# A change to a kernel

A Trainium2 kernel in Tile for eight cores. Each change is traced through the code before it is run; then its result is given, and at the end why.

## The inputs

From the reference program:

~~~python
kernel_name = 'mk_vit_tower_postln_d1_tok_img768_r4_0e045a'
~~~

The reference program's inputs, by name, type and shape, before any split over the cores:

~~~text
x: bfloat16 [64, 3, 224, 224]
L0_tok_W: bfloat16 [192, 768]
L0_attn_log_slope: bfloat16 [12]
L0_attn_Wq: bfloat16 [192, 192]
L0_attn_Wk: bfloat16 [192, 192]
L0_attn_Wv: bfloat16 [192, 192]
L0_attn_Wo: bfloat16 [192, 192]
L0_attn_Wg1: bfloat16 [192, 16]
L0_attn_Wg2: bfloat16 [16, 192]
L0_attn_ln_w: bfloat16 [192]
L0_attn_ln_b: bfloat16 [192]
L0_ffn_slots: bfloat16 [64, 192]
L0_ffn_scale: bfloat16 [64]
L0_ffn_fc1_weight: bfloat16 [64, 192, 768]
L0_ffn_fc1_bias: bfloat16 [64, 768]
L0_ffn_fc2_weight: bfloat16 [64, 768, 192]
L0_ffn_fc2_bias: bfloat16 [64, 192]
L0_ffn_norm_weight: bfloat16 [192]
~~~

## The kernel

This version passes the check below. Parts that the changes do not touch are left out, as marked.

~~~python
import concourse.bass as bass
import concourse.tile as tile
from concourse import mybir
from concourse.masks import make_identity
BF = mybir.dt.bfloat16
F32 = mybir.dt.float32
ALU = mybir.AluOpType
ACT = mybir.ActivationFunctionType
AX = mybir.AxisListType
ET = mybir.EngineType
NB = 8
N = 196
D = 192
# ... lines 14 to 29 stand in the diff
        "x": (ax, None, None, None),
        "L0_ffn_fc1_weight": (ax, None, None),
        "L0_ffn_fc1_bias": (ax, None),
        "L0_ffn_fc2_weight": (ax, None, None),
        "L0_ffn_fc2_bias": (ax, None),
    }
def kernel(tc: tile.TileContext, ins: dict, outs: list) -> None:
    nc = tc.nc
    ins = {k: v[(slice(None),) * len(v.shape)] for k, v in ins.items()}
    x = ins["x"]
    Wtok, lsl = ins["L0_tok_W"], ins["L0_attn_log_slope"]
    Wq, Wk, Wv, Wo = (ins["L0_attn_W" + c] for c in "qkvo")
    Wg1, Wg2 = ins["L0_attn_Wg1"], ins["L0_attn_Wg2"]
    lnw, lnb = ins["L0_attn_ln_w"], ins["L0_attn_ln_b"]
    slots, slscale = ins["L0_ffn_slots"], ins["L0_ffn_scale"]
    W1, b1 = ins["L0_ffn_fc1_weight"], ins["L0_ffn_fc1_bias"]
    W2, b2 = ins["L0_ffn_fc2_weight"], ins["L0_ffn_fc2_bias"]
    nw = ins["L0_ffn_norm_weight"]
    out = outs[0][(slice(None),) * 3]
    mm = nc.tensor.matmul
    from contextlib import ExitStack
    with ExitStack() as es:
        cst = es.enter_context(tc.tile_pool(name="cst", bufs=1))
        wk = es.enter_context(tc.tile_pool(name="wk", bufs=2))
        sm = es.enter_context(tc.tile_pool(name="sm", bufs=4))
        att_stack = ExitStack()
        at = att_stack.enter_context(tc.tile_pool(name="at", bufs=2))
        psF = es.enter_context(tc.tile_pool(name="psF", bufs=3, space=bass.MemoryType.PSUM))
        psE = es.enter_context(tc.tile_pool(name="psE", bufs=4, space=bass.MemoryType.PSUM))
        psA = es.enter_context(tc.tile_pool(name="psA", bufs=1, space=bass.MemoryType.PSUM))
# ... lines 60 to 62 left out
        nc.scalar.dma_start(out=lsb[:], in_=lsl.unsqueeze(0).broadcast_to([128, 12]))
        xs = []
        def load_x(u):
            t = at.tile([128, 14, 224], BF, name="xs", bufs=3)
            xs.append(t)
            for b in range(2):
                nc.sync.dma_start(out=t[64 * b + 48:64 * b + 64].rearrange("p a b -> p (a b)"),
                                  in_=x[2 * u + b, 0].rearrange("a b -> (a b)")[0:16 * 3136].rearrange("(p f) -> p f", p=16))
                for c in range(3):
                    nc.sync.dma_start(out=t[64 * b + 16 * c:64 * b + 16 * c + 16],
                                      in_=x[2 * u + b, c].rearrange("(nh p) w -> p nh w", p=16))
# ... lines 74 to 88 left out
        es.enter_context(tc.manual_schedule(engines={ET.PE, ET.Activation, ET.DVE, ET.Pool}))
# ... lines 90 to 96 left out
        pexp = cst.tile([TP, 8], F32, name="pexp")
        wT = cst.tile([128, 16, D], BF, name="wT")
# ... lines 99 to 105 left out
        ident = cst.tile([128, 128], BF, name="ident")
# ... lines 107 to 125 left out
        dec = cst.tile([128, 12, N], BF, name="dec")
# ... lines 127 to 131 left out
        hm = cst.tile([128, 2], F32, name="hm")
# ... lines 133 to 141 left out
        dex = decay_exps()
        next(dex)
        for p4 in range(4):
            pt = psF.tile([112, 4, D], BF, name="pf")
# ... lines 146 to 162 left out
        def gate_setup():
            pg = psF.tile([16, 2, 96], BF, name="pf")
            for h in range(2):
                nc.tensor.transpose(pg[:, h], wg1n[:, h], ident[0:96, 0:96])
            wg1T = cst.tile([16, 256], BF, name="wg1T")
            pgv = pg[:].rearrange("g h i -> g (h i)")
            nc.vector.tensor_copy(out=wg1T[:, 0:192], in_=pgv)
            nc.vector.tensor_copy(out=wg1T[:, 192:256], in_=pgv[:, 128:192])
            pg2 = psF.tile([128, 2, D], F32, name="pf")
            mm(pg2[:, 0], wg1T[:, 0:128], wg2n[:], start=True, stop=True)
            mm(pg2[:, 1], wg1T[:, 128:256], wg2n[:], start=True, stop=True)
            pad_weight(nc.vector, 2, pg2[:, 0], pg2[0:64, 1], pg2[64:128, 1])
        dec1 = cst.tile([M1, 4, 3, 2, M1], BF, name="dec1")
        def decay_setup():
            for q in range(3):
                nc.gpsimd.affine_select(out=dec[:, 4 * q:4 * q + 4], in_=dec[:, 4 * q:4 * q + 4], pattern=[[0, 4], [1, N]],
                                        compare_op=ALU.is_ge, fill=0.0, base=0, channel_multiplier=-1)
            dv = dec[0:M1, :, 0:M1].rearrange("m (g r) n -> m g r n", r=2)
            nc.vector.tensor_copy(out=dec1[:, :, 0], in_=dv[:, 0:4])
            nc.vector.tensor_copy(out=dec1[:, :, 1], in_=dec1[:, :, 0])
            for g in range(0, 4, 2):
                nc.vector.tensor_copy(out=dec1[:, g:g + 2, 2], in_=dv[:, 4:6])
        wo0 = cst.tile([128, 2, D], BF, name="wo0")
        def wo_setup():
            mo = cst.tile([128, 2], F32, name="mo")
            nc.vector.tensor_reduce(out=mo[:, 0:1], in_=wn0[:, 3], axis=AX.X, op=ALU.add)
            nc.vector.tensor_reduce(out=mo[0:64, 1:2], in_=wn1[:, 3], axis=AX.X, op=ALU.add)
            nc.vector.tensor_scalar(out=mo[:, 0:1], in0=mo[:, 0:1], scalar1=1.0 / D, scalar2=None, op0=ALU.mult)
            nc.vector.tensor_scalar(out=mo[0:64, 1:2], in0=mo[0:64, 1:2], scalar1=1.0 / D, scalar2=None, op0=ALU.mult)
            nc.vector.tensor_scalar(out=wo0[:, 0], in0=wn0[:, 3], scalar1=mo[:, 0:1], scalar2=0.5, op0=ALU.subtract, op1=ALU.mult)
            nc.vector.tensor_scalar(out=wot[0:64, 0, 0], in0=wn1[:, 3], scalar1=mo[0:64, 1:2], scalar2=0.5, op0=ALU.subtract, op1=ALU.mult)
            nc.vector.tensor_copy(out=wot[64:128, 0, 1], in_=wot[0:64, 0, 0])
            nc.vector.tensor_tensor(out=wo0[:, 1], in0=wo0[:, 0], in1=lnwb[:], op=ALU.mult)
            nc.vector.tensor_tensor(out=wot[0:64, 1, 0], in0=wot[0:64, 0, 0], in1=lnwb[0:64], op=ALU.mult)
            nc.vector.tensor_copy(out=wot[64:128, 1, 1], in_=wot[0:64, 1, 0])
# ... lines 198 to 200 left out
        b2b = cst.tile([32, 8, D], BF, name="b2b")
        def late_loads():
            nc.gpsimd.dma_start(out=nwb[:], in_=nw.unsqueeze(0).broadcast_to([TP, D]))
            nc.gpsimd.dma_start(out=sln[:], in_=slots[:, :])
            nc.gpsimd.dma_start(out=slsc[:], in_=slscale.unsqueeze(1))
            nc.gpsimd.dma_start(out=b2b[:].rearrange("p a b -> p (a b)"),
                                in_=b2.rearrange("a b -> (a b)").unsqueeze(0).broadcast_to([32, 8 * D]))
            for p in range(NP):
                nc.gpsimd.memset(yrecv[p][96:97], 1.0)
        def slot_setup():
            slf = cst.tile([64, D], F32, name="slf")
            sq = cst.tile([64, 1], F32, name="sq")
            nc.scalar.activation(out=slf[:], in_=sln[:], func=ACT.Square, accum_out=sq[:])
            yield
            nc.vector.tensor_scalar(out=sq[:], in0=sq[:], scalar1=1e-10, scalar2=None, op0=ALU.max)
            nc.gpsimd.tensor_tensor(out=sq[:], in0=sq[:], in1=pexp[0:64, 0:1], op=ALU.pow)
            yield
            slr = cst.tile([64, 1], F32, name="slr")
            nc.vector.tensor_tensor(out=slr[:], in0=sq[:], in1=slsc[:], op=ALU.mult)
            slb = cst.tile([64, 256], BF, name="slb")
            nc.vector.tensor_scalar(out=slb[:, 0:192], in0=sln[:], scalar1=slr[:], scalar2=None, op0=ALU.mult)
            nc.vector.tensor_copy(out=slb[:, 192:256], in_=slb[:, 128:192])
            yield
            psl = psF.tile([128, 2, 64], BF, name="pf")
            nc.tensor.transpose(psl[:, 0], slb[:, 0:128], ident[0:64, 0:64])
            nc.tensor.transpose(psl[:, 1], slb[:, 128:256], ident[0:64, 0:64])
            yield
            nc.scalar.copy(out=sl0[:, 64:128], in_=psl[:, 0])
            nc.scalar.copy(out=slbd[0:64, 0:64], in_=psl[0:64, 1])
            nc.scalar.copy(out=slbd[64:128, 64:128], in_=psl[64:128, 1])
            yield
        h1 = cst.tile([TP, NB, 2, D], BF, name="h1")
        cwT = cst.tile([64, NB, 2, TP], BF, name="cwT")
        rsum = cst.tile([TP, NB * 2], F32, name="rsum")
        NP = 2
        BP = NB // NP
        ysend = [cst.tile([96, 8, 2, 8, BP], BF, name=f"ysend{p}") for p in range(NP)]
        yrecv = [cst.tile([97, 8, 2, 8, BP], BF, name=f"yrecv{p}") for p in range(NP)]
        y2s = [cst.tile([8 * BP, 8, D], BF, name=f"y2s{p}") for p in range(NP)]
        y2r = [cst.tile([64, BP, D], BF, name=f"y2r{p}") for p in range(NP)]
        fin = cst.tile([TP, NB, 2, D], BF, name="fin")
# ... lines 242 to 247 stand in the diff
                mm(p0[:, b], wp[:, i, 0:128], hT0[:, b], start=True, stop=False)
                mm(p0[:, b], wp[:, i, 128 + 128 * b:256 + 128 * b], hT1[:], start=False, stop=True)
            p1 = psF.tile([128, N], F32, name="pf")
            mm(p1[:], wp[:, i, 448:576], hT0[:, 0], start=True, stop=False)
            mm(p1[:], wp[:, i, 384:512], hT0[:, 1], start=False, stop=False)
# ... lines 253 to 258 stand in the diff
            for lo, hi, outs_ in ((0, 128, [hT0[:, 0], hT0[:, 1]]), (128, 192, [hT1[0:64], hT1[64:128]])):
                ph = [psF.tile([128, N], F32, name="pf") for _ in range(2)]
                for p2 in range(16):
                    for b in range(2):
# ... lines 263 to 291 stand in the diff
            for b in range(2):
# ... lines 293 to 323 stand in the diff
            pts = [None] * 16
            og = at.tile([128, 3, N], BF, name="og")
            pos = [None] * 3
            def energy(i):
                g = i % 4
                r = slice(32 * g, 32 * g + 32)
# ... lines 330 to 350 stand in the diff
                    for g in range(4):
                        pr = g if quad < 2 else 4 + g % 2
                        b = quad if quad < 2 else g // 2
# ... lines 354 to 395 stand in the diff
                pa = psF.tile([TP, 2, D], F32, name="pf")
                for j in range(2):
# ... lines 398 to 561 stand in the diff
            def second(l2):
                po = psF.tile([nr, 2, D], F32, name="pf")
# ... lines 564 to 571 stand in the diff
                    for c in range(6):
# ... lines 573 to 592 stand in the diff
            pfs = []
            for b in range(2):
                bb = 2 * u + b
                pi, bi = divmod(bb, BP)
                pf = psF.tile([TP, 2, D], F32, name="pf")
# ... lines 598 to 669 stand in the diff
~~~

## The check

Each version is built for the chip and then run in the instruction-level simulator with its race detector on. The run must end, and the outputs must be finite and agree with the reference within bounds. A version can fail by a data race, a semaphore race, a deadlock, NaN or inf, wrong values, a read of memory that it has not written, or a refusal by the build. The simulator fills memory that was never written with NaN and refuses most reads of bytes that still belong to an earlier tile. Tile gives a tile its slot at its first write; tiles of one tag take their slots in the order in which the code first writes them, while other ready work may be reordered; a deadlock over slots is found when the kernel is built. The race detector takes semaphore waits and drains, with what follows from them, as order. Queue order serves between TensorE's matmuls and transposes, except in the row-tile case below; on another engine it does not order a compute instruction's write after an earlier compute instruction's read, whatever the distance. It also counts as data races, when nothing orders them, two engines on one PSUM bank and 32-partition quadrant, reads included; two matmuls from different row tiles of one tiling mode into one bank and quadrant; and two Pool instructions in which different Q7 cores both read or both write the same 16 partitions, the cores being counted from each operand's start partition. A wait on an engine's compute instruction covers its earlier compute instructions. Most reads of SBUF or PSUM bytes last written under another tensor's name are refused, padding included.

## Change 1, to the kernel above

~~~diff
--- before.py
+++ after.py
@@ -14,16 +14,82 @@
 M0, M1 = 128, 68
 TP = 98
 NU = NB // 2
-def weave(*items):
-    live = [[g, n, 0] for g, n in items]
-    while live:
-        it = min(live, key=lambda v: (v[2] + 0.5) / v[1])
-        it[2] += 1
-        if next(it[0], "end") == "end":
-            live.remove(it)
-def chain(*gens):
-    for g in gens:
-        yield from g
+class Planner:
+    def __init__(self, nslots):
+        self.free = {"PE": 0.0, "DVE": 0.0, "ACT": 0.0, "POOL": 0.0}
+        self.slots = [0.0] * nslots
+        self.held = 0
+        self.events = {}
+        self.ready = 0.0
+        self.end = 0.0
+        self.last = None
+        self.chained = True
+    def take(self, n):
+        self.slots.sort()
+        self.slots = self.slots[n:]
+    def release(self, n=1):
+        self.slots += [self.end + 0.1] * n
+    def rec(self, eng, cost):
+        start = max(self.free[eng], self.ready)
+        if self.chained and self.last not in (None, eng):
+            start = max(start, self.end + 0.15)
+        self.free[eng] = start + cost
+        self.end = max(self.end, start + cost)
+        self.last = eng
+    def delay(self, t):
+        self.end += t
+    def done(self, name):
+        self.events[name] = self.end
+    def run(self, gens):
+        live = []
+        now = max(self.free.values())
+        for prio, g, chained in gens:
+            live.append([prio, g, chained, now, next(g)])
+        while live:
+            best = None
+            for it in live:
+                eng, n, ev = it[4]
+                if ev is not None and ev not in self.events:
+                    continue
+                if n > len(self.slots):
+                    continue
+                t = max(it[3], self.free[eng], self.events.get(ev, 0.0))
+                if n:
+                    t = max(t, sorted(self.slots)[n - 1])
+                it.append(t)
+                if best is None or t < best[5] - 0.06 or (t < best[5] + 0.06 and it[0] < best[0]):
+                    best = it
+            assert best is not None, [(i[0], i[4]) for i in live]
+            self.ready = max(best[3], self.events.get(best[4][2], 0.0))
+            t = best[5]
+            for it in live:
+                del it[5:]
+            self.take(best[4][1])
+            self.chained = best[2]
+            self.last = None
+            self.end = t
+            nxt = next(best[1], None)
+            if nxt is None:
+                live.remove(best)
+                continue
+            best[4] = nxt
+            best[3] = self.end + 0.15 if best[2] else self.ready
+class Costed:
+    def __init__(self, planner, eng, name, fixed, per, special):
+        self.p, self.e, self.n, self.f, self.c, self.s = planner, eng, name, fixed, per, special
+    def __getattr__(self, op):
+        fn = getattr(self.e, op)
+        def call(*a, **k):
+            size = 0
+            for key in ("out", "in_", "in0"):
+                if key in k:
+                    m = 1
+                    for d in k[key].shape[1:]:
+                        m *= d
+                    size = max(size, m)
+            self.p.rec(self.n, self.s(op, k, size, self.f + self.c * size))
+            return fn(*a, **k)
+        return call
 def input_shard_spec():
     ax = ("core_a", "core_b", "hbm")
     return {
@@ -242,6 +308,20 @@
         allf = []
         state = {}
         s192 = float(D) ** -0.5
+        P = Planner(3)
+        V = Costed(P, nc.vector, "DVE", 0.08, 0.00104, lambda op, k, n, c: c)
+        S = Costed(P, nc.scalar, "ACT", 0.14, 0.00083, lambda op, k, n, c: c + (0.1 if "accum_out" in k else 0))
+        G = Costed(P, nc.gpsimd, "POOL", 0.18, 0.0011,
+                   lambda op, k, n, c: 0.3 + 0.165 * n if k.get("op") == ALU.pow else c + (0.1 if n == 192 else 0))
+        def mm(o, lhsT, rhs, share=1.0, **k):
+            n = 1
+            for d in o.shape[1:]:
+                n *= d
+            P.rec("PE", max(0.025, n * 0.0005) * share)
+            nc.tensor.matmul(o, lhsT, rhs, **k)
+        def tr(o, i, idn):
+            P.rec("PE", 0.06)
+            nc.tensor.transpose(o, i, idn)
         def proj(i, hT0, hT1):
             p0 = psF.tile([128, 2, N], F32, name="pf")
             for b in range(2):
@@ -253,6 +333,7 @@
             mm(p1[:], wp[:, i, 576:704], hT1[:], start=False, stop=True)
             return p0, p1
         def stage_f(u):
+            yield "PE", 2, f"E{u - 2}" if u >= 2 else None
             xt = xs[u]
             hT0 = at.tile([128, 2, N], BF, name="hT0")
             hT1 = at.tile([128, N], BF, name="hT1")
@@ -263,29 +344,38 @@
                         r = slice(64 * b, 64 * b + 64)
                         rhs = xt[r].rearrange("k nh (nw q) -> k nh nw q", q=16)[:, :, :, p2]
                         o = slice(0, 128) if hi == 128 else slice(64 * b, 64 * b + 64)
-                        mm(ph[b][o].rearrange("k (nh nw) -> k nh nw", nw=14), wT[r, p2, lo:hi], rhs,
+                        mm(ph[b][o].rearrange("k (nh nw) -> k nh nw", nw=14), wT[r, p2, lo:hi], rhs, share=0.5,
                            start=p2 == 0, stop=p2 == 15)
-                    if p2 % 8 == 7:
-                        yield
+                    if p2 == 7:
+                        yield "PE", 0, None
+                yield ("ACT" if u else "DVE"), 0, None
                 for b in range(2):
                     o = slice(0, 128) if hi == 128 else slice(64 * b, 64 * b + 64)
-                    (nc.scalar.copy if u else nc.vector.tensor_copy)(out=outs_[b], in_=ph[b][o])
-            yield
+                    (S.copy if u else V.tensor_copy)(out=outs_[b], in_=ph[b][o])
+                P.release(2)
+                yield "PE", 2, None
             p0, p1 = proj(0, hT0, hT1)
-            yield
+            yield "ACT", 0, None
             qr = at.tile([128, 3, N], BF, name="qr")
             q = at.tile([128, 2, 3, N], BF, name="q")
-            nc.scalar.activation(out=qr[:, 0:2], in_=p0[:], func=ACT.Silu)
-            nc.scalar.activation(out=qr[:, 2], in_=p1[:], func=ACT.Silu)
+            S.activation(out=qr[:, 0:2], in_=p0[:], func=ACT.Silu)
+            S.activation(out=qr[:, 2], in_=p1[:], func=ACT.Silu)
+            P.release(2)
+            yield ("POOL" if u else "DVE"), 0, None
+            eng = G if u else V
+            for par in range(2):
+                eng.tensor_scalar(out=q[:, par], in0=qr[:], scalar1=hm[:, par:par + 1], scalar2=0.0,
+                                  op0=ALU.mult, op1=ALU.add)
+            yield "PE", 2, None
             p0, p1 = proj(1, hT0, hT1)
-            yield
-            for par in range(2):
-                eng = nc.gpsimd if u else nc.vector
-                eng.tensor_scalar(out=q[:, par], in0=qr[:], scalar1=hm[:, par:par + 1], scalar2=0.0,
-                                        op0=ALU.mult, op1=ALU.add)
+            yield "ACT", 0, None
             k = at.tile([128, 3, N], BF, name="k")
-            nc.scalar.activation(out=k[:, 0:2], in_=p0[:], func=ACT.Silu)
-            nc.scalar.activation(out=k[:, 2], in_=p1[:], func=ACT.Silu)
+            S.activation(out=k[:, 0:2], in_=p0[:], func=ACT.Silu)
+            S.activation(out=k[:, 2], in_=p1[:], func=ACT.Silu)
+            P.release(2)
+            state[u] = [q, k, None, None]
+            P.done(f"Q{u}")
+            yield "PE", 2, None
             va, vb = vz[u % 2]
             pv0 = psF.tile([128, 2, D], F32, name="pf")
             pv1 = psF.tile([M1, 2, D], F32, name="pf")
@@ -293,31 +383,39 @@
                 for t, lo, hi in ((pv0, 0, M0), (pv1, M0, N)):
                     mm(t[:, b], hT0[:, b, lo:hi], wn0[:, 2], start=True, stop=False)
                     mm(t[:, b], hT1[:, lo:hi], wvp[:, b], start=False, stop=True)
-            yield
-            yield
+            yield "ACT", 0, None
             for t, vt, mp in ((pv0, va, M0), (pv1, vb, M1)):
                 for par in range(2):
-                    nc.scalar.activation(
+                    S.activation(
                         out=vt[:, :, :, par, 16 * par:16 * par + 16].rearrange("m b p d -> m (b p) d"),
                         in_=t[:].rearrange("m b (p r d) -> m (b p) r d", r=2, d=16)[:, :, par],
                         func=ACT.Silu)
+            P.release(2)
+            yield "PE", 2, None
             p0, p1 = proj(2, hT0, hT1)
-            yield
+            yield "ACT", 0, None
             g = at.tile([128, 3, N], BF, name="g")
-            nc.scalar.activation(out=g[:, 0:2], in_=p0[:], func=ACT.Tanh, scale=0.5)
-            nc.scalar.activation(out=g[:, 2], in_=p1[:], func=ACT.Tanh, scale=0.5)
+            S.activation(out=g[:, 0:2], in_=p0[:], func=ACT.Tanh, scale=0.5)
+            S.activation(out=g[:, 2], in_=p1[:], func=ACT.Tanh, scale=0.5)
+            P.release(2)
+            state[u][2] = g
+            P.done(f"G{u}")
             hb = at.tile([TP, 4, D], BF, name="hb", bufs=3)
-            state[u] = (q, k, g, hb)
-            for b in range(2):
+            state[u][3] = hb
+            for b in range(2):
+                yield "PE", 1, None
                 phh = psF.tile([TP, 2, D], F32, name="pf")
                 for j in range(2):
                     mm(phh[:, j], onesr[:], lnbr[:], start=True, stop=False)
                     mm(phh[:, j, 0:128], hT0[:, b, j::2], ident[:], start=False, stop=False)
                     mm(phh[:, j, 128:192], hT1[:, j::2], ident[:, 64 * b:64 * b + 64], start=False, stop=True)
-                yield
-                nc.scalar.copy(out=hb[:, 2 * b:2 * b + 2], in_=phh[:])
+                yield "ACT", 0, None
+                S.copy(out=hb[:, 2 * b:2 * b + 2], in_=phh[:])
+                P.release(1)
+            P.done(f"F{u}")
         def stage_e(u):
-            q, k, g_, hb = state[u]
+            yield "PE", 0, f"Q{u}"
+            q, k = state[u][:2]
             va, vb = vz[u % 2]
             Ed1 = at.tile([M1, 4, 3, 2, M1], BF, name="Ed1")
             Ed0 = [None] * 3
@@ -330,21 +428,21 @@
                 if i < 4:
                     pts[i] = pt = psE.tile([M1, 3, 2, M1], F32, name="pe")
                     for k_ in range(3):
-                        mm(pt[:, k_], k[r, k_, M0:N], q[r, :, k_, M0:N], start=True, stop=True)
+                        mm(pt[:, k_], k[r, k_, M0:N], q[r, :, k_, M0:N], share=0.6, start=True, stop=True)
                 else:
                     quad = i // 4 - 1
                     pts[i] = pt = psE.tile([128, 2, N], F32, name="pe")
-                    mm(pt[:], k[r, quad, 0:M0], q[r, :, quad, :], start=True, stop=True)
+                    mm(pt[:], k[r, quad, 0:M0], q[r, :, quad, :], share=0.6, start=True, stop=True)
             def decayed(i):
                 g = i % 4
                 if i < 4:
-                    nc.vector.tensor_tensor(out=Ed1[:, g], in0=pts[i][:], in1=dec1[:, g], op=ALU.mult)
+                    V.tensor_tensor(out=Ed1[:, g], in0=pts[i][:], in1=dec1[:, g], op=ALU.mult)
                     return
                 quad = i // 4 - 1
                 if g == 0:
                     Ed0[quad] = at.tile([128, 4, 2, N], BF, name="Ed0", bufs=3)
                 hh = 2 * g if quad < 2 else 2 * (4 + g % 2)
-                nc.vector.tensor_tensor(out=Ed0[quad][:, g], in0=pts[i][:], in1=dec[:, hh:hh + 2], op=ALU.mult)
+                V.tensor_tensor(out=Ed0[quad][:, g], in0=pts[i][:], in1=dec[:, hh:hh + 2], op=ALU.mult)
             def values(quad):
                 pos[quad] = po = psA.tile([128, N], F32, name="po")
                 for step in range(4):
@@ -354,42 +452,51 @@
                         o = po[32 * g:32 * g + 32]
                         par = step % 2
                         if step < 2:
-                            mm(o, va[:, b, pr, par], Ed0[quad][:, g, par], start=step == 0, stop=False,
+                            mm(o, va[:, b, pr, par], Ed0[quad][:, g, par], share=0.3, start=step == 0, stop=False,
                                tile_position=(0, 32 * g))
                         else:
-                            mm(o[:, M0:N], vb[:, b, pr, par], Ed1[:, g, quad, par], start=False, stop=step == 3,
+                            mm(o[:, M0:N], vb[:, b, pr, par], Ed1[:, g, quad, par], share=0.3, start=False, stop=step == 3,
                                tile_position=(0, 32 * g))
             def gated(quad):
-                nc.vector.scalar_tensor_tensor(out=og[:, quad], in0=g_[:, quad], scalar=1.0, in1=pos[quad][:],
-                                               op0=ALU.add, op1=ALU.mult)
+                V.scalar_tensor_tensor(out=og[:, quad], in0=state[u][2][:, quad], scalar=1.0, in1=pos[quad][:],
+                                       op0=ALU.add, op1=ALU.mult)
             for i in range(4):
                 energy(i)
-            yield
             for i in range(16):
+                yield "DVE", 0, f"G{u}" if i == 9 else None
                 decayed(i)
                 if i % 2 and i + 4 < 16:
                     energy(i + 3)
                     energy(i + 4)
                 if i in (8, 12):
                     values(i // 4 - 2)
-                if i in (9, 13):
+                if i in (10, 14):
                     gated(i // 4 - 2)
-                yield
             values(2)
-            yield
-            gated(2)
-            state[u] = (og, hb)
+            yield "DVE", 0, None
+            P.delay(0.5)
+            state[u].append(og)
+            P.done(f"V{u}")
+            def last():
+                gated(2)
+                P.done(f"E{u}")
+            state[u].append(last)
         def stats(sx, sx2, n):
             mn = sm.tile([TP, n], F32, name=f"mn{n}")
             vr = sm.tile([TP, n], F32, name=f"vr{n}")
-            nc.vector.tensor_scalar(out=mn[:], in0=sx, scalar1=-1.0 / D, scalar2=None, op0=ALU.mult)
+            V.tensor_scalar(out=mn[:], in0=sx, scalar1=-1.0 / D, scalar2=None, op0=ALU.mult)
             yield mn, vr
-            nc.vector.tensor_tensor(out=vr[:], in0=mn[:], in1=mn[:], op=ALU.mult)
+            V.tensor_tensor(out=vr[:], in0=mn[:], in1=mn[:], op=ALU.mult)
             yield mn, vr
-            nc.vector.scalar_tensor_tensor(out=vr[:], in0=vr[:], scalar=-1.0, in1=sx2, op0=ALU.mult, op1=ALU.add)
+            V.scalar_tensor_tensor(out=vr[:], in0=vr[:], scalar=-1.0, in1=sx2, op0=ALU.mult, op1=ALU.add)
             yield mn, vr
+        def square(src, acc, scale=1.0):
+            junk = wk.tile([TP, D], BF, name="junk", bufs=3)
+            S.activation(out=junk[:], in_=src, func=ACT.Square, scale=scale, accum_out=acc)
         def stage_b(u):
-            og, hb = state[u]
+            yield "DVE", 0, f"V{u}"
+            hb, og, last = state[u][3:6]
+            last()
             sa = sm.tile([TP, 4], F32, name="sa")
             rs = sm.tile([TP, 4], F32, name="rs")
             def oproj(v, b):
@@ -398,164 +505,186 @@
                     mm(pa[:, j], og[:, b, j::2], wo0[:, v], start=True, stop=False)
                     mm(pa[:, j], og[:, 2, j::2], wot[:, v, b], start=False, stop=True)
                 return pa
-            def square(src, acc, scale=1.0):
-                junk = wk.tile([TP, D], BF, name="junk", bufs=3)
-                nc.scalar.activation(out=junk[:], in_=src, func=ACT.Square, scale=scale, accum_out=acc)
-            pa = oproj(0, 0)
-            yield
-            pb = oproj(0, 1)
-            for j in range(2):
-                square(pa[:, j], sa[:, j:j + 1], s192)
-            yield
-            for j in range(2):
-                square(pb[:, j], sa[:, 2 + j:3 + j], s192)
-            yield
-            nc.vector.tensor_scalar(out=sa[:], in0=sa[:], scalar1=1e-5, scalar2=None, op0=ALU.add)
-            nc.gpsimd.tensor_tensor(out=rs[:], in0=sa[:], in1=pexp[:, 0:4], op=ALU.pow)
-            pws = [oproj(1, 0), oproj(1, 1)]
-            yield
-            yield
+            for b in range(2):
+                yield "PE", 1, None
+                pa = oproj(0, b)
+                yield "ACT", 0, None
+                for j in range(2):
+                    square(pa[:, j], sa[:, 2 * b + j:2 * b + j + 1], s192)
+                P.release(1)
+            yield "DVE", 0, None
+            V.tensor_scalar(out=sa[:], in0=sa[:], scalar1=1e-5, scalar2=None, op0=ALU.add)
+            yield "POOL", 0, None
+            G.tensor_tensor(out=rs[:], in0=sa[:], in1=pexp[:, 0:4], op=ALU.pow)
             xr = at.tile([TP, 4, D], BF, name="xr")
             sx = sm.tile([TP, 4], F32, name="sx")
             sx2 = sm.tile([TP, 4], F32, name="sx2")
-            for i in range(4):
-                nc.vector.scalar_tensor_tensor(out=xr[:, i], in0=pws[i // 2][:, i % 2], scalar=rs[:, i:i + 1], in1=hb[:, i],
-                                               op0=ALU.mult, op1=ALU.add, accum_out=sx[:, i:i + 1])
-                square(xr[:, i], sx2[:, i:i + 1], s192)
-                if i % 2:
-                    yield
-            yield
+            for b in range(2):
+                yield "PE", 1, f"F{u}"
+                pw = oproj(1, b)
+                yield "DVE", 0, None
+                for j in range(2):
+                    i = 2 * b + j
+                    V.scalar_tensor_tensor(out=xr[:, i], in0=pw[:, j], scalar=rs[:, i:i + 1], in1=hb[:, i],
+                                           op0=ALU.mult, op1=ALU.add, accum_out=sx[:, i:i + 1])
+                P.release(1)
+                yield "ACT", 0, None
+                for j in range(2):
+                    square(xr[:, 2 * b + j], sx2[:, 2 * b + j:2 * b + j + 1], s192)
+            yield "DVE", 0, None
             for mn, vr in stats(sx[:], sx2[:], 4):
-                yield
+                yield "DVE", 0, None
             rc = sm.tile([TP, 8], F32, name="rc")
             rr = sm.tile([TP, 8], F32, name="rr")
             iv = sm.tile([TP, 4], F32, name="iv")
-            nc.vector.tensor_scalar(out=rc[:, 0:4], in0=vr[:], scalar1=1e-5, scalar2=None, op0=ALU.add)
-            nc.gpsimd.tensor_tensor(out=rr[:, 0:4], in0=rc[:, 0:4], in1=pexp[:, 0:4], op=ALU.pow)
-            yield
-            nc.vector.reciprocal(out=iv[:], in_=rc[:, 0:4])
-            yield
-            nc.vector.tensor_tensor(out=iv[:], in0=iv[:], in1=vr[:], op=ALU.mult)
-            yield
-            nc.vector.tensor_scalar(out=rc[:, 4:8], in0=iv[:], scalar1=1e-5, scalar2=None, op0=ALU.add)
-            r = rr[:, 4:8]
+            V.tensor_scalar(out=rc[:, 0:4], in0=vr[:], scalar1=1e-5, scalar2=None, op0=ALU.add)
+            yield "POOL", 0, None
+            G.tensor_tensor(out=rr[:, 0:4], in0=rc[:, 0:4], in1=pexp[:, 0:4], op=ALU.pow)
+            V.reciprocal(out=iv[:], in_=rc[:, 0:4])
+            yield "DVE", 0, None
             nbm = sm.tile([TP, 4], F32, name="nbm")
-            nc.vector.tensor_tensor(out=nbm[:], in0=mn[:], in1=rr[:, 0:4], op=ALU.mult)
+            V.tensor_tensor(out=nbm[:], in0=mn[:], in1=rr[:, 0:4], op=ALU.mult)
+            V.tensor_tensor(out=iv[:], in0=iv[:], in1=vr[:], op=ALU.mult)
             hu = h1[:, 2 * u:2 * u + 2].rearrange("t b j d -> t (b j) d")
             hw = wk.tile([TP, 4, D], BF, name="hw", bufs=4)
             ss = sm.tile([TP, 4], F32, name="ss")
-            for i in range(4):
-                nc.gpsimd.tensor_scalar(out=hu[:, i], in0=xr[:, i], scalar1=rr[:, i:i + 1], scalar2=nbm[:, i:i + 1],
-                                        op0=ALU.mult, op1=ALU.add)
-            nc.gpsimd.tensor_tensor(out=r, in0=rc[:, 4:8], in1=pexp[:, 4:8], op=ALU.pow)
-            yield
-            yield
+            r = rr[:, 4:8]
             nwv = nwb[:].unsqueeze(1).broadcast_to([TP, 2, D])
             for b in range(2):
-                yield
-                nc.vector.tensor_tensor(out=hw[:, 2 * b:2 * b + 2], in0=hu[:, 2 * b:2 * b + 2], in1=nwv, op=ALU.mult)
+                yield "POOL", 0, None
+                for i in (2 * b, 2 * b + 1):
+                    G.tensor_scalar(out=hu[:, i], in0=xr[:, i], scalar1=rr[:, i:i + 1], scalar2=nbm[:, i:i + 1],
+                                    op0=ALU.mult, op1=ALU.add)
+                yield "DVE", 0, None
+                if b == 0:
+                    V.tensor_scalar(out=rc[:, 4:8], in0=iv[:], scalar1=1e-5, scalar2=None, op0=ALU.add)
+                V.tensor_tensor(out=hw[:, 2 * b:2 * b + 2], in0=hu[:, 2 * b:2 * b + 2], in1=nwv, op=ALU.mult)
+                yield "ACT", 0, None
                 for i in (2 * b, 2 * b + 1):
                     square(hw[:, i], ss[:, i:i + 1])
-            yield
-            yield
+                if b == 0:
+                    G.tensor_tensor(out=r, in0=rc[:, 4:8], in1=pexp[:, 4:8], op=ALU.pow)
+            yield "DVE", 0, None
             c = sm.tile([TP, 4], F32, name="c")
-            nc.vector.tensor_tensor(out=c[:], in0=ss[:], in1=r, op=ALU.mult)
-            yield
-            nc.vector.tensor_tensor(out=c[:], in0=c[:], in1=r, op=ALU.mult)
-            yield
-            nc.vector.tensor_scalar(out=c[:], in0=c[:], scalar1=1e-10, scalar2=None, op0=ALU.max)
-            nc.gpsimd.tensor_tensor(out=c[:], in0=c[:], in1=pexp[:, 0:4], op=ALU.pow)
-            yield
-            yield
-            yield
-            nc.vector.tensor_tensor(out=c[:], in0=c[:], in1=r, op=ALU.mult)
-            yield
+            V.tensor_tensor(out=c[:], in0=ss[:], in1=r, op=ALU.mult)
+            yield "DVE", 0, None
+            V.tensor_tensor(out=c[:], in0=c[:], in1=r, op=ALU.mult)
+            yield "DVE", 0, None
+            V.tensor_scalar(out=c[:], in0=c[:], scalar1=1e-10, scalar2=None, op0=ALU.max)
+            yield "POOL", 0, None
+            G.tensor_tensor(out=c[:], in0=c[:], in1=pexp[:, 0:4], op=ALU.pow)
+            yield "DVE", 0, None
+            V.tensor_tensor(out=c[:], in0=c[:], in1=r, op=ALU.mult)
+            yield "DVE", 0, None
             tk = at.tile([TP, 4, D], BF, name="tk")
             for i in range(4):
-                nc.vector.tensor_scalar(out=tk[:, i], in0=hw[:, i], scalar1=c[:, i:i + 1], scalar2=None, op0=ALU.mult)
+                V.tensor_scalar(out=tk[:, i], in0=hw[:, i], scalar1=c[:, i:i + 1], scalar2=None, op0=ALU.mult)
+            yield "PE", 2, None
             pt0 = psF.tile([128, 4, TP], BF, name="pf")
             pt1 = psF.tile([128, 2, TP], BF, name="pf")
             for i in range(4):
-                o = 64 * (i // 2)
-                nc.tensor.transpose(pt0[:, i], tk[:, i, 0:128], ident[0:TP, 0:TP])
+                tr(pt0[:, i], tk[:, i, 0:128], ident[0:TP, 0:TP])
             for i in range(4):
                 o = 64 * (i // 2)
-                nc.tensor.transpose(pt1[o:o + 64, i % 2], tk[:, i, 128:192], ident[0:TP, 0:TP])
-            yield
+                tr(pt1[o:o + 64, i % 2], tk[:, i, 128:192], ident[0:TP, 0:TP])
+            yield "ACT", 0, None
             tT0 = wk.tile([128, 4, TP], BF, name="tT0", bufs=4)
             tT1 = wk.tile([128, 2, TP], BF, name="tT1", bufs=4)
-            nc.scalar.copy(out=tT0[:], in_=pt0[:])
-            nc.scalar.copy(out=tT1[:], in_=pt1[:])
+            S.copy(out=tT0[:], in_=pt0[:])
+            S.copy(out=tT1[:], in_=pt1[:])
+            P.release(2)
             state[u] = (hw, rr, tT0, tT1)
-        def dispatch(u):
+            P.done(f"B{u}")
+        def dispatch(u, *evs):
+            for ev in evs:
+                yield "PE", 0, ev
+            yield "PE", 1, f"B{u}"
             hw, rr, tT0, tT1 = state[u]
             r = rr[:, 4:8]
             pl = psF.tile([128, 2, TP], F32, name="pf")
             mm(pl[:], sl0[:, 64:192], tT0[:, 0:2], start=True, stop=False)
             mm(pl[:], sl0[:, 0:128], tT0[:, 2:4], start=False, stop=False)
             mm(pl[:], slbd[:], tT1[:], start=False, stop=True)
-            yield
+            yield "DVE", 0, None
             mx = sm.tile([128, 1], F32, name="mx")
-            nc.vector.tensor_reduce(out=mx[:], in_=pl[:], axis=AX.XY, op=ALU.max, negate=True)
+            V.tensor_reduce(out=mx[:], in_=pl[:], axis=AX.XY, op=ALU.max, negate=True)
+            yield "ACT", 0, None
             ex = wk.tile([128, 2, TP], BF, name="ex")
             sme = sm.tile([128, 1], F32, name="sme")
-            nc.scalar.activation(out=ex[:], in_=pl[:], func=ACT.Exp, bias=mx[:], accum_out=sme[:])
-            yield
-            nc.vector.reciprocal(out=sme[:], in_=sme[:])
-            yield
-            nc.vector.tensor_scalar(out=ex[:], in0=ex[:], scalar1=sme[:], scalar2=None, op0=ALU.mult)
+            S.activation(out=ex[:], in_=pl[:], func=ACT.Exp, bias=mx[:], accum_out=sme[:])
+            P.release(1)
+            yield "DVE", 0, None
+            V.reciprocal(out=sme[:], in_=sme[:])
+            yield "DVE", 0, None
+            V.tensor_scalar(out=ex[:], in0=ex[:], scalar1=sme[:], scalar2=None, op0=ALU.mult)
+            yield "PE", 1, None
             pE = psF.tile([TP, 2, 2, 64], BF, name="pf")
             for j in range(2):
-                nc.tensor.transpose(pE[:, j].rearrange("t b s -> t (b s)"), ex[:, j], ident[:])
-            yield
+                tr(pE[:, j].rearrange("t b s -> t (b s)"), ex[:, j], ident[:])
+            yield "DVE", 0, None
             eT = wk.tile([TP, 2, 2, 64], BF, name="eT")
-            nc.vector.tensor_tensor(out=eT[:], in0=pE[:],
-                                    in1=r.rearrange("t (b j) -> t j b", b=2).unsqueeze(3).broadcast_to([TP, 2, 2, 64]),
-                                    op=ALU.mult)
+            V.tensor_tensor(out=eT[:], in0=pE[:],
+                            in1=r.rearrange("t (b j) -> t j b", b=2).unsqueeze(3).broadcast_to([TP, 2, 2, 64]),
+                            op=ALU.mult)
+            P.release(1)
+            yield "PE", 1, None
             py = psF.tile([96, 2, 2, 64], F32, name="pf")
             for b in range(2):
                 for h in range(2):
                     for j in range(2):
                         mm(py[:, b, h], hw[:, 2 * b + j, 96 * h:96 * h + 96], eT[:, j, b], start=j == 0, stop=j == 1)
-            yield
+            yield "ACT", 0, None
             for b in range(2):
                 pi, bi = divmod(2 * u + b, BP)
-                nc.scalar.copy(out=ysend[pi][:, :, :, :, bi],
-                               in_=py[:, b].rearrange("d h (S l) -> d S h l", l=8))
-            yield
+                S.copy(out=ysend[pi][:, :, :, :, bi], in_=py[:, b].rearrange("d h (S l) -> d S h l", l=8))
+            P.release(1)
+            P.done(f"D{u}")
         def combine_w(u):
+            yield "PE", 1, f"D{u}"
             hw, rr, tT0, tT1 = state[u]
             pl = psF.tile([TP, 4, 64], F32, name="pf")
             for i in range(4):
                 mm(pl[:, i], tT0[:, i], sl0[:, 64:128], start=True, stop=False)
                 mm(pl[:, i], tT1[:, i % 2], slbd[:, 64 * (i // 2):64 * (i // 2) + 64], start=False, stop=True)
-            yield
+            yield "DVE", 0, None
             mx = sm.tile([TP, 4], F32, name="mxc")
-            nc.vector.tensor_reduce(out=mx[:], in_=pl[:], axis=AX.X, op=ALU.max)
-            yield
+            V.tensor_reduce(out=mx[:], in_=pl[:], axis=AX.X, op=ALU.max)
+            yield "DVE", 0, None
             dl = wk.tile([TP, 4, 64], F32, name="dl")
-            nc.vector.tensor_tensor(out=dl[:], in0=pl[:], in1=mx[:].unsqueeze(2).broadcast_to([TP, 4, 64]), op=ALU.subtract)
+            V.tensor_tensor(out=dl[:], in0=pl[:], in1=mx[:].unsqueeze(2).broadcast_to([TP, 4, 64]), op=ALU.subtract)
+            P.release(1)
+            yield "ACT", 0, None
             ec = wk.tile([TP, 4, 64], BF, name="ec")
-            nc.scalar.activation(out=ec[:], in_=dl[:], func=ACT.Exp)
-            yield
+            S.activation(out=ec[:], in_=dl[:], func=ACT.Exp)
+            yield "PE", 1, None
             pc = psF.tile([64, 4, TP], BF, name="pf")
             for i in range(4):
-                nc.tensor.transpose(pc[:, i], ec[:, i], ident[0:TP, 0:TP])
-            yield
+                tr(pc[:, i], ec[:, i], ident[0:TP, 0:TP])
+            yield "DVE", 0, None
             sc = sm.tile([TP, 4], F32, name="sc")
-            nc.vector.tensor_reduce(out=sc[:], in_=ec[:], axis=AX.X, op=ALU.add)
-            nc.scalar.copy(out=cwT[:, 2 * u:2 * u + 2].rearrange("s b j t -> s (b j) t"), in_=pc[:])
-            yield
-            nc.vector.reciprocal(out=rsum[:, 4 * u:4 * u + 4], in_=sc[:])
+            V.tensor_reduce(out=sc[:], in_=ec[:], axis=AX.X, op=ALU.add)
+            yield "ACT", 0, None
+            S.copy(out=cwT[:, 2 * u:2 * u + 2].rearrange("s b j t -> s (b j) t"), in_=pc[:])
+            P.release(1)
+            V.reciprocal(out=rsum[:, 4 * u:4 * u + 4], in_=sc[:])
+            P.done(f"C{u}")
         groups = [list(range(8))]
         def a2a_out(p):
+            us = range(p * NU // NP, (p + 1) * NU // NP)
+            for u in us:
+                yield "POOL", 0, f"D{u}"
             with tc.collective(replica_groups=groups, shared_outs=[yrecv[p][0:96]], sems=1) as cc:
                 inc = cc.remote_dma_broadcast_einops(
                     yrecv[p][0:96].rearrange("p R h l b -> p R (h l b)"),
                     ysend[p][:].rearrange("p S h l b -> p S (h l b)"),
                     remote_sem=cc.sems[0], rearrange="R p S f -> S p R f")
                 cc.wait_inc(cc.sems[0], inc, acquire=[yrecv[p][0:96]])
-        def experts(p):
+            P.rec("POOL", 0.2)
+            P.delay(3.0)
+            P.done(f"Y{p}")
+        def experts(p, *evs):
+            for ev in evs:
+                yield "PE", 0, ev
             yr = yrecv[p]
             nr = 8 * BP
             ges = [None] * 4
@@ -564,8 +693,13 @@
                 for q in range(2):
                     for c in range(6):
                         mm(po[:, q], ges[l2][:, q, c], w2s[:, l2 * 2 + q, c], start=c == 0, stop=c == 5)
-                nc.vector.tensor_tensor(out=y2s[p][:, 2 * l2:2 * l2 + 2], in0=po[:], in1=b2b[:, 2 * l2:2 * l2 + 2], op=ALU.add)
+                P.done(f"X{p}{l2}")
+                return po
+            def bias(l2, po):
+                V.tensor_tensor(out=y2s[p][:, 2 * l2:2 * l2 + 2], in0=po[:], in1=b2b[:, 2 * l2:2 * l2 + 2], op=ALU.add)
+                P.release(1)
             for l2 in range(4):
+                yield "PE", 0, f"Y{p}"
                 pf = psE.tile([128, 2, 6, nr], F32, name="pe")
                 for q in range(2):
                     l = l2 * 2 + q
@@ -573,20 +707,33 @@
                         o = pf[:, q, c].rearrange("f (R b) -> f R b", b=BP)
                         mm(o, w1s[0:96, l, 0, c::6], yr[0:96, :, 0, l, :], start=True, stop=False)
                         mm(o, w1s[0:97, l, 1, c::6], yr[0:97, :, 1, l, :], start=False, stop=True)
-                    yield
+                    if q == 0:
+                        yield "PE", 0, None
+                if l2:
+                    yield "PE", 1, None
+                    po = second(l2 - 1)
+                yield "ACT", 0, None
                 ges[l2] = ge = wk.tile([128, 2, 6, nr], BF, name="ge", bufs=2)
-                nc.scalar.activation(out=ge[:], in_=pf[:], func=ACT.Gelu)
+                S.activation(out=ge[:], in_=pf[:], func=ACT.Gelu)
                 if l2:
-                    second(l2 - 1)
-                    yield
-            second(3)
-            yield
-        def a2a_back(p):
+                    yield "DVE", 0, None
+                    bias(l2 - 1, po)
+            yield "PE", 1, None
+            po = second(3)
+            yield "DVE", 0, None
+            bias(3, po)
+            yield "POOL", 0, None
             with tc.collective(replica_groups=groups, shared_outs=[y2r[p][:]], sems=1) as cc:
                 inc = cc.remote_dma_broadcast_einops(
                     y2r[p][:], y2s[p][:], remote_sem=cc.sems[0], rearrange="R (S b) l d -> S (R l) b d", sizes={"S": 8})
                 cc.wait_inc(cc.sems[0], inc, acquire=[y2r[p][:]])
+            P.rec("POOL", 0.2)
+            P.delay(3.0)
+            P.done(f"Z{p}")
         def final(u):
+            yield "PE", 0, "B3"
+            yield "PE", 0, f"C{u}"
+            yield "PE", 2, f"Z{u * NP // NU}"
             sx = sm.tile([TP, 4], F32, name="fsx")
             sx2 = sm.tile([TP, 4], F32, name="fsx2")
             xf = wk.tile([TP, 4, D], F32, name="xf")
@@ -598,72 +745,85 @@
                 pfs.append(pf)
                 for j in range(2):
                     mm(pf[:, j], cwT[:, bb, j], y2r[pi][:, bi], start=True, stop=True)
-            yield
-            for i in range(4):
-                nc.vector.scalar_tensor_tensor(out=xf[:, i], in0=pfs[i // 2][:, i % 2], scalar=rsum[:, 4 * u + i:4 * u + i + 1],
-                                               in1=h1[:, 2 * u + i // 2, i % 2], op0=ALU.mult, op1=ALU.add,
-                                               accum_out=sx[:, i:i + 1])
-                junk = wk.tile([TP, D], BF, name="junk", bufs=3)
-                nc.scalar.activation(out=junk[:], in_=xf[:, i], func=ACT.Square, scale=s192, accum_out=sx2[:, i:i + 1])
-            yield
+            for b in range(2):
+                yield "DVE", 0, None
+                for i in (2 * b, 2 * b + 1):
+                    V.scalar_tensor_tensor(out=xf[:, i], in0=pfs[b][:, i % 2], scalar=rsum[:, 4 * u + i:4 * u + i + 1],
+                                           in1=h1[:, 2 * u + b, i % 2], op0=ALU.mult, op1=ALU.add,
+                                           accum_out=sx[:, i:i + 1])
+                P.release(1)
+                for i in (2 * b, 2 * b + 1):
+                    square(xf[:, i], sx2[:, i:i + 1], s192)
+            yield "DVE", 0, None
             for mn, vr in stats(sx[:], sx2[:], 4):
-                yield
+                yield "DVE", 0, None
             rs = sm.tile([TP, 4], F32, name="rsf")
-            nc.vector.tensor_scalar(out=vr[:], in0=vr[:], scalar1=1e-5, scalar2=None, op0=ALU.add)
-            nc.gpsimd.tensor_tensor(out=rs[:], in0=vr[:], in1=pexp[:, 0:4], op=ALU.pow)
-            yield
-            yield
+            V.tensor_scalar(out=vr[:], in0=vr[:], scalar1=1e-5, scalar2=None, op0=ALU.add)
+            yield "POOL", 0, None
+            G.tensor_tensor(out=rs[:], in0=vr[:], in1=pexp[:, 0:4], op=ALU.pow)
+            yield "DVE", 0, None
             nb_ = sm.tile([TP, 4], F32, name="nbf")
-            nc.vector.tensor_tensor(out=nb_[:], in0=mn[:], in1=rs[:], op=ALU.mult)
-            yield
+            V.tensor_tensor(out=nb_[:], in0=mn[:], in1=rs[:], op=ALU.mult)
+            yield "DVE", 0, None
             for i in range(4):
                 o = fin[:, 2 * u + i // 2, i % 2]
                 if i % 2:
-                    nc.scalar.activation(out=o, in_=xf[:, i], func=ACT.Identity, scale=rs[:, i:i + 1], bias=nb_[:, i:i + 1])
+                    S.activation(out=o, in_=xf[:, i], func=ACT.Identity, scale=rs[:, i:i + 1], bias=nb_[:, i:i + 1])
                 else:
-                    nc.vector.tensor_scalar(out=o, in0=xf[:, i], scalar1=rs[:, i:i + 1], scalar2=nb_[:, i:i + 1],
-                                            op0=ALU.mult, op1=ALU.add)
+                    V.tensor_scalar(out=o, in0=xf[:, i], scalar1=rs[:, i:i + 1], scalar2=nb_[:, i:i + 1],
+                                    op0=ALU.mult, op1=ALU.add)
+            yield "POOL", 0, None
             gather(u)
-            yield
+            P.done(f"O{u}")
         def gather(u):
+            if not allf:
+                att_stack.close()
+                fp = es.enter_context(tc.tile_pool(name="fp", bufs=1, reuse_waits="tile"))
+                for v in range(NU):
+                    allf.append(fp.tile([TP, 8, 4 * D], BF, name=f"allf{v}"))
             dst = allf[u]
             with tc.collective(replica_groups=groups, shared_outs=[dst[:]], sems=1) as cc:
                 inc = cc.remote_dma_broadcast_einops(
                     dst[:], fin[:, 2 * u:2 * u + 2].rearrange("p b j d -> p (b j d)"),
                     remote_sem=cc.sems[0], repeat="R p f -> S p R f")
                 cc.wait_inc(cc.sems[0], inc, acquire=[dst[:]])
+            P.rec("POOL", 0.2)
             ov = out.rearrange("(R b) (t j) d -> t R b j d", b=NB, j=2)[:, :, 2 * u:2 * u + 2]
             for R in range(8):
                 nc.sync.dma_start(out=ov[:, R], in_=dst[:, R].rearrange("t (b j d) -> t b j d", b=2, j=2))
-        def once(f, *a):
-            f(*a)
-            yield
-        f0 = stage_f(0)
-        for _ in range(3):
-            next(f0)
-        for _ in dex:
-            pass
-        gate_setup()
-        next(f0)
-        next(f0)
-        decay_setup()
-        for _ in f0:
-            pass
-        wo_setup()
-        late_loads()
-        weave((stage_e(0), 18), (stage_f(1), 13))
+        def chain(*gens):
+            for g in gens:
+                yield from g
+        def startup():
+            f0 = stage_f(0)
+            steps = 0
+            for y in f0:
+                steps += 1
+                if steps == 3:
+                    for _ in dex:
+                        pass
+                    gate_setup()
+                if steps == 5:
+                    decay_setup()
+                if "Q0" in P.events:
+                    break
+                P.take(y[1])
+            wo_setup()
+            late_loads()
+            yield ("PE", 2, None)
+            yield from f0
+        def slots_gen():
+            yield "ACT", 0, "F1"
+            for _ in slot_setup():
+                yield "ACT", 0, None
         load_x(3)
-        weave((stage_e(1), 18), (stage_f(2), 13), (chain(slot_setup(), stage_b(0)), 34))
-        weave((stage_e(2), 18), (stage_f(3), 13), (stage_b(1), 30))
-        weave((stage_e(3), 18), (stage_b(2), 30), (chain(dispatch(0), dispatch(1), once(a2a_out, 0), combine_w(0)), 20))
-        weave((stage_b(3), 30), (chain(dispatch(2), combine_w(1), experts(0), once(a2a_back, 0)), 24))
-        att_stack.close()
-        fp = es.enter_context(tc.tile_pool(name="fp", bufs=1, reuse_waits="tile"))
-        for u in range(NU):
-            allf.append(fp.tile([TP, 8, 4 * D], BF, name=f"allf{u}"))
-        weave((dispatch(3), 6), (combine_w(2), 6))
-        a2a_out(1)
-        weave((combine_w(3), 5), (final(0), 10), (final(1), 11))
-        weave((experts(1), 12))
-        a2a_back(1)
-        weave((final(2), 10), (final(3), 10))
+        P.run([
+            (5, chain(startup(), stage_f(1), stage_f(2), stage_f(3)), True),
+            (4, chain(*[stage_e(u) for u in range(NU)]), False),
+            (1, chain(slots_gen(), *[stage_b(u) for u in range(NU)]), True),
+            (2, chain(dispatch(0, "F3"), dispatch(1), dispatch(2), dispatch(3)), True),
+            (3, chain(a2a_out(0), a2a_out(1)), True),
+            (6, chain(combine_w(0), combine_w(1), combine_w(2), combine_w(3)), True),
+            (7, chain(experts(0), experts(1)), True),
+            (8, chain(final(0), final(1), final(2), final(3)), True),
+        ])
~~~

### Trace

1. Hunks in order.
 - `weave`/`chain` are replaced by `Planner` and `Costed`, which choose the emission order from modelled times.
 - `P = Planner(3)`, wrappers `V`, `S`, `G`, and a new `mm` and `tr`, touching no memory.
 - `stage_f`: yields become (engine, psF slots, event) triples; events `Q`, `G`, `F`; gate `E{u-2}`.
 - `stage_e`: starts at `Q{u}`; `G{u}` is asked for at `i == 9`; `gated` for quads 0 and 1 moves to i = 10 and 14; quad 2's moves into a closure `last`. Tag `po`, psA, bufs=1.
 - `stage_b`: starts at `V{u}`, calls `last()`, takes one psF tile at a time, reorders small operations.
 - `dispatch`, `combine_w`, `a2a_out`, `experts`, `final`: same operations, with the collective of `a2a_back` moved into `experts`, new triples; psF and psE tiles.
 - `gather`: closes `at` and opens `fp` on its first call.
 - Bottom: `startup`, `slots_gen`, `load_x(3)` ahead of `P.run`, and eight prioritised chains.

2. Planner mechanics. A segment's time is `t = max(it[3], self.free[eng], self.events.get(ev, 0.0))`, raised to the time at which the psF slots it asks for are free, and the smallest t is emitted first. A segment with an unset event is skipped. `manual_schedule(engines={ET.PE, ET.Activation, ET.DVE, ET.Pool})` covers the four compute engines, so the emission order is taken as the order on each queue.

3. Do the wrappers break a call? `mm` is rebound in the kernel's own scope, so `gate_setup` now calls the new one with `start`/`stop` in `**k`; P exists by then. `call` reads `.shape` of `out`, `in_` and `in0`, all access patterns in these calls. Nothing fails here.

4. psF slots. In `startup` the triples taken are 2, 0, 0, 2, 0, 0, 2, 0, 0, 2, 0; each pair is released before the next 2. The twelfth breaks out before `take` and is yielded again as `("PE", 2, None)`. At step 3 two `ph` tiles are held while `gate_setup` uses the third bank for `pg`, then again for `pg2` once `pg`'s copies are done. `psl` in `slot_setup` is uncounted, but then only `stage_f` holds psF (at most 2), since `dispatch` waits for `F3`. The total is 3, within bufs=3.

5. `load_x(3)` now precedes `stage_f(0)`. `xs` has three buffers, so tile 3 needs tile 0's release, which follows PE reads. The load is on `nc.sync`, outside the manual engines, and no read of `xs[0]` needs it. It only waits.

6. Can `values(0)` at i = 8 read `va` before the Silu writes, as `G{u}` is asked for only at i = 9? After `Q{u}` the pv segment runs on PE for 8 × 0.096 = 0.77, and the activations start near Q+1.1. Segment i = 8 falls at 4 × 0.504 + 4 × 0.488 = about Q+4.0. Contention by `stage_b` is about one segment. For these numbers the writes come first.

7. psA. `pos[quad] = po = psA.tile([128, N], F32, name="po")` has one buffer, so each `values` needs the preceding `gated` to have read its tile. Within one unit: `values(0)` at 8, `gated(0)` at 10, `values(1)` at 12, `gated(1)` at 14, `values(2)` after 15. That part is sound. `gated(2)` sits in `last`, run by `stage_b(u)` alone. Is `last()` of unit 0 emitted before `values(0)` of unit 1?

8. What holds each one back. `stage_b(0)` follows `slots_gen()` in its chain, and that begins with `yield "ACT", 0, "F1"`. So `last()` of unit 0 comes after the end of `stage_f(1)`. `stage_e(1)` begins with `yield "PE", 0, f"Q{u}"`, that is Q1, and asks only for G1 at i = 9. Neither is E0. Nothing in the code forces the safe order, so the modelled times decide.

9. Does `stage_e(0)` delay `stage_e(1)` past Q1? From Q0 it needs about 16 × 0.49 + 2 × 0.28 = 8.4 on DVE. `stage_f(0)` needs about 6.3 from Q0 to F0, and `stage_f(1)` about 10 more to Q1 (64 matmuls at 0.049, copies, two projections, Silu, two Pool multiplies of 0.83). Q1 is near Q0+16.5. `stage_e(0)` is done, and DVE has no other costed work, as `stage_b(0)` has not begun. `stage_e(1)` starts at Q1.

10. From Q1 to F1 in `stage_f(1)`, with 0.15 at each hop:
 - pv: 0.15 + 0.77;
 - Silu: 0.15 + 4 × 0.30;
 - `proj(2)`: 0.15 + 0.69;
 - Tanh: 0.15 + 0.77, which sets G1 near Q1+4.0;
 - two phh rounds: 2 × (0.15 + 0.38 + 0.15 + 0.46) = 2.3.
 
 F1 is near Q1+6.3. Six `slots_gen` segments follow, each adding at least 0.15 though unrecorded in cost. `last()` of unit 0 therefore comes near Q1+7.2.

11. `stage_e(1)` is unchained, so its segments follow at DVE's pace. i = 8 at Q1+4.0 emits `values(0)`. i = 9 at Q1+4.5 has G1. i = 10 at Q1+5.0 emits `decayed(10)` and then `gated(0)`, whose `in1=pos[quad][:]` is unit 1's `po`. The margin to `last()` is about 2, and contention on PE or ACT only moves F1 later.

12. The queues then hold:
 - PE: `values(2)` of unit 0, ..., `values(0)` of unit 1, which needs the sole psA slot.
 - DVE: ..., `gated(0)` of unit 1, ..., `gated(2)` of unit 0.
 
 The slot is freed only by `gated(2)` of unit 0. On DVE that stands behind `gated(0)` of unit 1, which needs the matmuls of `values(0)` of unit 1, which need the slot. The Trainium skill's PSUM page has VectorE queues strictly FIFO, so DVE does not step past the blocked read. The cycle closes. The replaced code had `gated(2)` inside `stage_e`, ahead of the next unit's `values(0)`.

13. Remaining places. `hb` and `og` of a unit are set before `stage_b` unpacks them, since V follows G. `xr` waits on `F{u}` for `hb`. The `at` pool closes after B3, when all its users are emitted. `experts` takes psE without counting, but Y0 comes two dispatches and 3.0 after F3, beyond `stage_e(3)`. No earlier fault shows.

14. Weighing. The one fault is the psA slot cycle between units 0 and 1. It is fixed by the emission order, so it would be met on every schedule and when the kernel is built, before values or races can matter. The residual doubt is the exactness of modelled costs, with a margin of about 2 in 5. Forecast: the build will report a deadlock over the `po` slot.

Verdict before the run: it deadlocks (chance of passing: 6 in 100).

### Result

The version deadlocked.

~~~text
concourse.bass_interp.DeadlockException: Deadlock detected!
Tile po_836 (needed by I-837, InstMatmult from kernel.py::321) is waiting for a slot of tag 'po' (without tag= or offset=, a tile's tag is its name) of pool 'psA' (bufs=1); all of that tag's slots are held by po_666.
If the tiles on a line above must be live at the same time, raise bufs= for their tag or give some of them another tag.
Core 0, ins I-838, InstMatmult from kernel.py::321 deadlocked waiting for instruction I-837, InstMatmult from kernel.py::321 to start in instruction I-838
Core 0, ins I-839, InstMatmult from kernel.py::321 deadlocked waiting for instruction I-837, InstMatmult from kernel.py::321 to start in instruction I-839
Core 0, ins I-841, InstMatmult from kernel.py::321 deadlocked waiting for instruction I-839, InstMatmult from kernels/tile_own_d
~~~

## Trying a fix

Steps 7, 8 and 12 found it: `po_836` is unit 1's first `po`, requested by I-837, and `po_666`, unit 0's quad 2, holds psA's only slot until `last()`. `values(0)` needs E{u-1}; its G{u} gate, one segment late, shares step 6's reliance on timing.

~~~diff
--- before.py
+++ after.py
@@ -464,5 +464,7 @@
                 energy(i)
             for i in range(16):
-                yield "DVE", 0, f"G{u}" if i == 9 else None
+                if i == 8 and u:
+                    yield "DVE", 0, f"E{u - 1}"
+                yield "DVE", 0, f"G{u}" if i == 8 else None
                 decayed(i)
                 if i % 2 and i + 4 < 16:
~~~

Emission of `values(0)` now follows `last()` of the preceding unit and the Silu writes of its own `va` and `vb`, whatever the modelled times. E0 needs F1 and V0, neither of which needs the held segment, and later units repeat that pattern, so the planner should not stall. At most four psE tiles stay live while it waits. The remaining risk is a fault later in the new interleaving, in the experts, the finals or the reused pool. Chance of passing: 77 in 100.

The patched version passed the check.

The run confirms that the two gates remove the slot cycle for the check; the patched version was not run on a chip. The E wait cures the fault and keeps `last` in `stage_b`. Placed ahead of `decayed(8)`, it also holds that multiply, giving up overlap between neighbouring units. The G move was not tested alone, so its need is unproven. The units given to `po_836` and `po_666` are likely: "held by po_666" names none.

## Why change 1 failed

The deciding rule is the slot wait that the message states, with the code's emission order, which `manual_schedule` makes the order on each compute engine's queue: the last read of the tile that holds the slot must not stand on its in-order queue behind an instruction that depends on the tag's next tile. Before the change, `gated(2)` stood inside `stage_e`, and a separate `weave` call for each unit's `stage_e` kept the units in order, so that read always came before the next unit's `values(0)`.

On a chip. The build stops while the instructions are being ordered, so no program exists and nothing reaches a chip.

The trace in hindsight. Steps 7 to 12 decide the case and hold. Step 1 is wrong that `stage_b` takes one psF tile at a time, since `pt0` and `pt1` are taken together after `yield "PE", 2, None`. Step 2 leaves out that times within 0.06 of each other are decided by priority. Neither touches the slot cycle.

The result settles step 14's doubt about modelled costs as far as the order goes: the cycle formed, on the tag that the forecast named. Which units met stays likely, since the message prints tile numbers and no units. Step 2 took emission order as queue order from the `manual_schedule` line alone, and the message fits that.

The patched version passed, so no second fault was hidden there for the check. That supports step 13's remarks on the later stages under the patched emission order, but tests none of them alone. Step 6's reliance on modelled times was not seen to fail; the patched version replaces it with an event.

To carry over. When a generator scheduler moves the last read of a `bufs=1` tile into another generator, check that no order the scheduler can choose puts that read, or work that it needs, behind an instruction on the same in-order queue that depends on the tag's next tile. An event that forces the read to be emitted before the next tile's first write is one sufficient way.
